# Two cross-attentions, a self-attention and an MLP with conditioned layer norms

A Trainium2 kernel in Tile, and a series of changes to it. Each change is traced through the code, then its result is given.

The inputs are float32 with B = 8 batches, N = 512 tokens (NT = 4) and a context of S = 77 tokens; the residual of every batch stays in SBUF in `xres`. Each attention phase walks over (batch, feature chunk) units: `scores` makes softmax probabilities for a unit (in `self_phase`, for one token tile of a unit), and `outputs` transposes the previous ones on TensorE, multiplies them by the values into a PSUM tile `po`, and evacuates that into an `oT` tile. `Filler` is a first-in-first-out queue of generators (`queries`, `project`, `prelude`, `values`) whose matmuls `pump` slips between those transposes. Inside the attention phases `tc.manual_schedule(engines={ENG.PE})` keeps TensorE in the order written, while VectorE and ScalarE evacuate PSUM and GpSimd updates the residual. Tiles of one tag share a fixed number of slots, and a new tile waits until every reader of an older one has finished.

## The inputs

The reference program's inputs, by name, type and shape:

~~~text
x: float32 [8, 512, 512]
ctx_1024: float32 [8, 77, 512]
cond_1024: float32 [8, 512]
L0_xcond_Wq: float32 [512, 512]
L0_xcond_bq: float32 [512]
L0_xcond_Wkv: float32 [512, 1024]
L0_xcond_bkv: float32 [1024]
L0_xcond_Wp: float32 [512, 512]
L0_xcond_bp: float32 [512]
L0_xcond_Wss_q: float32 [512, 1024]
L0_xcond_bss_q: float32 [1024]
L0_xcond_Wss_kv: float32 [512, 1024]
L0_xcond_bss_kv: float32 [1024]
L1_xcond_W_mod: float32 [512, 3072]
L1_xcond_b_mod: float32 [3072]
L1_xcond_W_qkv: float32 [512, 1536]
L1_xcond_b_qkv: float32 [1536]
L1_xcond_W_proj: float32 [512, 512]
L1_xcond_b_proj: float32 [512]
L1_xcond_W_qc: float32 [512, 512]
L1_xcond_b_qc: float32 [512]
L1_xcond_W_kvc: float32 [512, 1024]
L1_xcond_b_kvc: float32 [1024]
L1_xcond_W_cproj: float32 [512, 512]
L1_xcond_b_cproj: float32 [512]
L1_xcond_W_mlp1: float32 [512, 2048]
L1_xcond_b_mlp1: float32 [2048]
L1_xcond_W_mlp2: float32 [2048, 512]
L1_xcond_b_mlp2: float32 [512]
~~~

## The kernel

This version passes the check below.

~~~python
from collections import deque
from contextlib import ExitStack
from itertools import islice
import concourse.bass as bass
import concourse.tile as tile
from concourse import mybir
from concourse.bass import ts
from concourse.masks import make_identity
from concourse._compat import with_exitstack
F32 = mybir.dt.float32
I32 = mybir.dt.int32
AF = mybir.ActivationFunctionType
ALU = mybir.AluOpType
AX = mybir.AxisListType
PSUM = bass.MemoryType.PSUM
ENG = mybir.EngineType
P = 128
H = 512
KC = H // P
NH = 16
HD = H // NH
SCALE = HD ** -0.5
RSQRT_SEED = float(0x5F3759DF)
class Filler:
    def __init__(self):
        self.q = deque()
        self.done = set()
        self.credit = 0.0
        self.left = 0
        self.rate = 0.0
    def add(self, key, gen, n=4):
        self.q.append((key, gen))
        self.left += n
    def pace(self, slots):
        self.rate = self.left / slots
    def step(self):
        while self.q:
            key, gen = self.q[0]
            try:
                next(gen)
                self.left -= 1
                return True
            except StopIteration:
                self.done.add(key)
                self.q.popleft()
        return False
    def pump(self):
        self.credit += self.rate
        while self.credit >= 1.0:
            self.credit -= 1.0
            if not self.step():
                self.credit = 0.0
                return
    def need(self, key):
        while key not in self.done:
            assert self.q, key
            if not self.step():
                break
        assert key in self.done, key
    def drain(self):
        while self.step():
            pass
@with_exitstack
def tile_pixart_block(ctx: ExitStack, tc: tile.TileContext, a: dict, out: bass.AP):
    nc = tc.nc
    x, ctx_in, cond = a["x"], a["ctx_1024"], a["cond_1024"]
    B, N, _ = x.shape
    S = ctx_in.shape[1]
    NT = N // P
    MLP = a["L1_xcond_W_mlp1"].shape[1]
    MC = MLP // P
    const = ctx.enter_context(tc.tile_pool(name="const", bufs=1))
    xpool = ctx.enter_context(tc.tile_pool(name="xres", bufs=1))
    wpool = ctx.enter_context(tc.tile_pool(name="weights", bufs=5))
    rowp = ctx.enter_context(tc.tile_pool(name="rows", bufs=2))
    small = ctx.enter_context(tc.tile_pool(name="small", bufs=4))
    def load_w(name, u, rows=False, pool=wpool):
        t = pool.tile([P, KC, H], F32, tag="w", name=f"w_{name}_{u}")
        w = a[name]
        src = w[ts(u, H), :] if rows else w[:, ts(u, H)]
        nc.sync.dma_start(out=t, in_=src.rearrange("(k p) f -> p k f", p=P))
        return t
    def load_row(name, u, tag, parts=P):
        t = rowp.tile([parts, H], F32, tag=tag, bufs=1 if tag == "bv" else 2, name=f"row_{name}_{u}")
        nc.sync.dma_start(out=t, in_=a[name][ts(u, H)].partition_broadcast(parts))
        return t
    ident = const.tile([P, P], F32, name="ident")
    make_identity(nc, ident)
    sel = const.tile([B, B, P], F32, name="sel")
    nc.vector.tensor_copy(sel, ident[:B, :B].unsqueeze(2).to_broadcast([B, B, P]))
    col_names = [
        ("L0_xcond_bss_q", 8), ("L0_xcond_bss_kv", 8), ("L1_xcond_b_mod", 24),
        ("L0_xcond_bq", 4), ("L0_xcond_bkv", 8), ("L1_xcond_b_qkv", 12),
        ("L1_xcond_b_qc", 4), ("L1_xcond_b_kvc", 8), ("L1_xcond_b_mlp1", MC),
    ]
    col_at, n_cols = {}, 0
    for name, n in col_names:
        col_at[name] = n_cols
        n_cols += n
    bcol = const.tile([P, n_cols], F32, name="bcol")
    mod_q = const.tile([P, 8, B], F32, name="mod_q")
    mod_kv = const.tile([P, 8, B], F32, name="mod_kv")
    mod_l1 = const.tile([P, 24, B], F32, name="mod_l1")
    csT = const.tile([P, KC, B], F32, name="csT")
    gate_a = const.tile([B, H], F32, name="gate_a")
    gate_m = const.tile([B, H], F32, name="gate_m")
    def bias_cols(name, n=1, at=0):
        c = col_at[name] + at
        return bcol[:, c : c + n]
    def mod_unit(wname, bname, u, dst, psp, tag, gate=None, plus_one=False):
        w = load_w(wname, u)
        ps = psp.tile([P, H], F32, tag=tag, name=f"mod_ps_{wname}_{u}")
        if gate is not None:
            for k in range(KC):
                nc.tensor.matmul(
                    ps[:B, :], lhsT=csT[:, k, :], rhs=w[:, k, :],
                    start=(k == 0), stop=(k == KC - 1),
                )
            b_row = load_row(bname, u, "bv", parts=B)
            nc.vector.tensor_tensor(gate, ps[:B, :], b_row, ALU.add)
            return
        for j in range(KC):
            for k in range(KC):
                nc.tensor.matmul(
                    ps[:, j * B : (j + 1) * B], lhsT=w[:, k, ts(j, P)], rhs=csT[:, k, :],
                    start=(k == 0), stop=(k == KC - 1),
                )
        d = dst[:, KC * u : KC * (u + 1), :]
        nc.vector.tensor_tensor(
            d,
            ps[:, : KC * B].rearrange("p (j b) -> p j b", b=B),
            bias_cols(bname, KC, KC * u).unsqueeze(2).to_broadcast([P, KC, B]),
            ALU.add,
        )
        if plus_one:
            nc.vector.tensor_scalar(d, d, 1.0, None, ALU.add)
    xr = [None] * B
    with tc.tile_pool(name="setup", bufs=1) as sp, tc.tile_pool(
        name="setup_ps", bufs=2, space=PSUM
    ) as spp:
        c_sb = sp.tile([B, H], F32, name="c_sb")
        nc.sync.dma_start(out=c_sb, in_=cond)
        brow = sp.tile([n_cols, P], F32, name="brow")
        for name, n in col_names:
            at = col_at[name]
            nc.sync.dma_start(
                out=brow[at : at + n, :],
                in_=a[name][0 : n * P].rearrange("(c p) -> c p", p=P),
            )
        cs = sp.tile([B, H], F32, name="cs")
        nc.scalar.activation(cs, c_sb, AF.Silu)
        bp = spp.tile([P, H], F32, tag="ps", name="bcol_ps")
        nc.tensor.transpose(bp[:, :n_cols], brow, ident[:n_cols, :n_cols])
        nc.vector.tensor_copy(bcol, bp[:, :n_cols])
        for name in ("L0_xcond_bq", "L1_xcond_b_qkv", "L1_xcond_b_qc"):
            nc.vector.tensor_scalar(
                bias_cols(name, KC), bias_cols(name, KC), SCALE, None, ALU.mult
            )
        cp = spp.tile([P, H], F32, tag="ps", name="csT_ps")
        for k in range(KC):
            nc.tensor.transpose(cp[:, k * B : (k + 1) * B], cs[:, ts(k, P)], ident[:B, :B])
        nc.vector.tensor_copy(csT.rearrange("p k b -> p (k b)"), cp[:, : KC * B])
        mod_unit("L0_xcond_Wss_kv", "L0_xcond_bss_kv", 0, mod_kv, spp, "ps", plus_one=True)
        mod_unit("L0_xcond_Wss_kv", "L0_xcond_bss_kv", 1, mod_kv, spp, "ps")
        mod_unit("L0_xcond_Wss_q", "L0_xcond_bss_q", 0, mod_q, spp, "ps", plus_one=True)
        mod_unit("L0_xcond_Wss_q", "L0_xcond_bss_q", 1, mod_q, spp, "ps")
        for b in range(B):
            xr[b] = xpool.tile([P, NT, H], F32, name=f"x_{b}")
            nc.sync.dma_start(out=xr[b], in_=x[b].rearrange("(t p) d -> p t d", p=P))
            if b == 0:
                w_l0 = [load_w("L0_xcond_Wkv", 0), load_w("L0_xcond_Wkv", 1),
                        load_w("L0_xcond_Wq", 0), load_w("L0_xcond_Wp", 0)]
    def ln_stats(tiles, rows, eps, nm):
        n = len(tiles)
        mv = small.tile([P, NT, 2], F32, tag="mv", name=f"mv_{nm}")
        for i, t in enumerate(tiles):
            st = small.tile([P, 6], F32, tag="st", name=f"st_{nm}_{i}")
            nc.vector.bn_stats(st[:rows], t)
            nc.vector.bn_aggr(mv[:rows, i, :], st[:rows])
        v = small.tile([P, NT], F32, tag="ln_v", name=f"lnv_{nm}")
        y = small.tile([P, NT], F32, tag="ln_y", name=f"lny_{nm}")
        t = small.tile([P, NT], F32, tag="ln_t", name=f"lnt_{nm}")
        v, y, t = v[:rows, :n], y[:rows, :n], t[:rows, :n]
        nc.vector.tensor_scalar(v, mv[:rows, :n, 1], eps, None, ALU.add)
        nc.vector.tensor_scalar(
            y.bitcast(I32), v.bitcast(I32), -0.5, RSQRT_SEED, ALU.mult, ALU.add
        )
        nc.vector.tensor_scalar(v, v, -0.5, None, ALU.mult)
        for _ in range(4):
            nc.vector.tensor_tensor(t, y, y, ALU.mult)
            nc.vector.tensor_tensor(t, t, v, ALU.mult)
            nc.vector.scalar_tensor_tensor(y, t, 1.5, y, ALU.add, ALU.mult)
        return mv, y
    def normalise(dst, src, mv, y, i, rows):
        nc.vector.tensor_scalar(
            dst, src, mv[:rows, i, 0:1], y[:, i : i + 1], ALU.subtract, ALU.mult
        )
    def ln_T(b, eps, nm, pool, psp, res, scale=None, shift=None, bufs=5):
        xb = xr[b]
        mv, y = ln_stats([xb[:, t, :] for t in range(NT)], P, eps, f"{nm}{b}")
        xh = pool.tile([P, NT, H], F32, tag="xh", bufs=1, name=f"xh_{nm}{b}")
        for t in range(NT):
            normalise(xh[:, t, :], xb[:, t, :], mv, y, t, P)
        for k in range(KC):
            pt = psp.tile([P, H], F32, tag="t", name=f"lnT_ps_{nm}{b}_{k}")
            for t in range(NT):
                nc.tensor.transpose(pt[:, ts(t, P)], xh[:, t, ts(k, P)], ident)
            o = pool.tile([P, N], F32, tag="xnT", bufs=bufs, name=f"xnT_{nm}{b}_{k}")
            if scale is None:
                nc.scalar.copy(o, pt)
            else:
                nc.scalar.activation(
                    o, pt, AF.Identity, bias=shift[:, k, b : b + 1], scale=scale[:, k, b : b + 1]
                )
            res.append(o)
            yield
    def mm_T(ps, w, j, xT):
        for k in range(KC):
            nc.tensor.matmul(
                ps, lhsT=w[:, k, ts(j, P)], rhs=xT[k], start=(k == 0), stop=(k == KC - 1)
            )
            yield
    def mm_N(ps, w, xT, cols):
        for k in range(KC):
            nc.tensor.matmul(
                ps, lhsT=xT[k][:, cols], rhs=w[:, k, :], start=(k == 0), stop=(k == KC - 1)
            )
            yield
    def run(gen):
        for _ in gen:
            pass
    def add_residual(b, t, ps, b_row, gate, pool, nm):
        tmp = pool.tile([P, H], F32, tag="res", bufs=2, name=f"res_{nm}{b}_{t}")
        nc.vector.tensor_tensor(tmp, ps, b_row, ALU.add)
        if gate is not None:
            nc.gpsimd.tensor_tensor(tmp, tmp, gate, ALU.mult)
        nc.gpsimd.tensor_tensor(xr[b][:, t, :], xr[b][:, t, :], tmp, ALU.add)
    def gate_rows(gate, b, pool, psp, nm):
        ps = psp.tile([P, H], F32, tag="m", name=f"gate_ps_{nm}{b}")
        nc.tensor.matmul(ps, lhsT=sel[:, b, :], rhs=gate, start=True, stop=True)
        g = pool.tile([P, H], F32, tag="gate", bufs=1, name=f"gate_{nm}{b}")
        nc.scalar.copy(g, ps)
        return g
    with tc.tile_pool(name="ps_s", bufs=2, space=PSUM) as ps_s, tc.tile_pool(
        name="ps_m", bufs=2, space=PSUM
    ) as ps_m:
        def cross_phase(nm, eps, w, names, modulated, work, stack, between=None):
            w_k, w_v, w_q, w_o = w
            bq, bkv, bo_row = names
            R = B * S
            HB = R // 2
            kT = work.tile([P, KC, R], F32, tag="ckT", bufs=1, name=f"ckT_{nm}")
            vs = work.tile([S, B, H], F32, tag="cv", bufs=1, name=f"cv_{nm}")
            prep = tc.alloc_tile_pool(name=f"prep_{nm}", bufs=2)
            cT = prep.tile([P, KC, R], F32, tag="cT", bufs=1, name=f"cT_{nm}")
            for b in range(B):
                cx = prep.tile([S, H], F32, tag="cx", bufs=2, name=f"cx_{nm}{b}")
                nc.sync.dma_start(out=cx, in_=ctx_in[b])
                mv, y = ln_stats([cx], S, eps, f"c{nm}{b}")
                normalise(cx, cx, mv, y, 0, S)
                pt = ps_m.tile([P, H], F32, tag="t", name=f"cT_ps_{nm}{b}")
                for k in range(KC):
                    nc.tensor.transpose(pt[:, ts(k, S)], cx[:, ts(k, P)], ident[:S, :S])
                for k in range(KC):
                    d = cT[:, k, ts(b, S)]
                    if modulated:
                        nc.vector.tensor_scalar(
                            d, pt[:, ts(k, S)],
                            mod_kv[:, k, b : b + 1], mod_kv[:, KC + k, b : b + 1],
                            ALU.mult, ALU.add,
                        )
                if not modulated:
                    nc.vector.tensor_copy(
                        cT[:, :, ts(b, S)], pt[:, : KC * S].rearrange("p (k s) -> p k s", s=S)
                    )
                pv = ps_m.tile([P, H], F32, tag="m", name=f"cv_ps_{nm}{b}")
                for k in range(KC):
                    nc.tensor.matmul(
                        pv[:S, :], lhsT=cT[:, k, ts(b, S)], rhs=w_v[:, k, :],
                        start=(k == 0), stop=(k == KC - 1),
                    )
                nc.scalar.copy(vs[:, b, :], pv[:S, :])
            for j in range(KC):
                for g in range(2):
                    pk = ps_m.tile([P, H], F32, tag="m", name=f"ckT_ps_{nm}{j}_{g}")
                    for k in range(KC):
                        nc.tensor.matmul(
                            pk[:, :HB], lhsT=w_k[:, k, ts(j, P)], rhs=cT[:, k, ts(g, HB)],
                            start=(k == 0), stop=(k == KC - 1),
                        )
                    nc.scalar.activation(
                        kT[:, j, ts(g, HB)], pk[:, :HB], AF.Identity, bias=bias_cols(bkv, 1, j)
                    )
            prep.release()
            work = stack.enter_context(tc.tile_pool(name=f"work_{nm}", bufs=2))
            fill = Filler()
            st = [dict(xT=[], q={}, o=[]) for _ in range(B)]
            def queries(b, fc):
                pq = ps_m.tile([P, H], F32, tag="m", name=f"q_ps_{nm}{b}_{fc}")
                yield from mm_T(pq, w_q, fc, st[b]["xT"])
                qT = work.tile([P, N], F32, tag="qT", bufs=2, name=f"qT_{nm}{b}_{fc}")
                nc.scalar.activation(
                    qT, pq, AF.Identity, bias=bias_cols(bq, 1, fc), scale=SCALE
                )
                st[b]["q"][fc] = qT
            def project(b, t):
                pr = ps_m.tile([P, H], F32, tag="m", name=f"proj_ps_{nm}{b}_{t}")
                yield from mm_N(pr, w_o, st[b]["o"], ts(t, P))
                add_residual(b, t, pr, bo_row, None, work, nm)
                if t == NT - 1 and between is not None:
                    between(b)
            def scores(b, fc):
                nmf = f"{nm}{b}_{fc}"
                qT = st[b]["q"].pop(fc)
                sc = [ps_s.tile([P, 2, H], F32, tag="s", name=f"s_{nmf}_{i}") for i in range(2)]
                for t in range(NT):
                    for h in range(4):
                        nc.tensor.matmul(
                            sc[h // 2][:, h % 2, ts(t, S)],
                            lhsT=qT[ts(h, HD), ts(t, P)], rhs=kT[ts(h, HD), fc, ts(b, S)],
                            start=True, stop=True,
                        )
                ps = []
                for i in range(2):
                    sv = sc[i][:, :, : NT * S].rearrange("p r (t s) -> p r t s", s=S)
                    mx = small.tile([P, 2, NT], F32, tag="mx", name=f"mx_{nmf}_{i}")
                    nc.vector.tensor_reduce(mx, sv, AX.X, ALU.max)
                    p = work.tile([P, 2, NT, S], F32, tag="p", bufs=4, name=f"p_{nmf}_{i}")
                    nc.vector.tensor_tensor(
                        p, sv, mx.unsqueeze(3).to_broadcast([P, 2, NT, S]), ALU.subtract
                    )
                    nc.scalar.activation(p, p, AF.Exp)
                    sm = small.tile([P, 2, NT], F32, tag="sums", name=f"sm_{nmf}_{i}")
                    nc.vector.tensor_reduce(sm, p, AX.X, ALU.add)
                    nc.vector.reciprocal(sm, sm)
                    nc.vector.tensor_tensor(
                        p, p, sm.unsqueeze(3).to_broadcast([P, 2, NT, S]), ALU.mult
                    )
                    ps.append(p)
                return ps
            def outputs(b, fc, ps):
                nmf = f"{nm}{b}_{fc}"
                pTs = []
                for h in range(4):
                    if h % 2 == 0:
                        pTs.append(
                            work.tile([S, 2, H], F32, tag="pT", bufs=2, name=f"pT_{nmf}_{h}")
                        )
                    pp = ps_m.tile([P, H], F32, tag="t", name=f"pT_ps_{nmf}_{h}")
                    for t in range(NT):
                        nc.tensor.transpose(pp[:S, ts(t, P)], ps[h // 2][:, h % 2, t, :], ident)
                    nc.scalar.copy(pTs[-1][:, h % 2, :], pp[:S, :])
                    fill.pump()
                po = ps_m.tile([P, H], F32, tag="m", name=f"o_ps_{nmf}")
                for h in range(4):
                    nc.tensor.matmul(
                        po[ts(h, HD), :],
                        lhsT=vs[:, b, fc * P + h * HD : fc * P + (h + 1) * HD],
                        rhs=pTs[h // 2][:, h % 2, :],
                        start=True, stop=True,
                    )
                o = work.tile([P, H], F32, tag="oT", bufs=7, name=f"oT_{nmf}")
                nc.vector.tensor_scalar(o, po, bias_cols(bkv, 1, KC + fc), None, ALU.add)
                st[b]["o"].append(o)
            def prelude(b):
                if modulated:
                    return ln_T(
                        b, eps, nm, work, ps_m, st[b]["xT"], mod_q[:, 0:KC, :], mod_q[:, KC:, :]
                    )
                return ln_T(b, eps, nm, work, ps_m, st[b]["xT"])
            units = [(b, fc) for b in range(B) for fc in range(KC)]
            run(prelude(0))
            run(queries(0, 0))
            fill.done.add(("q", 0, 0))
            before, ln = None, {}
            for n, (b, fc) in enumerate(units):
                fill.need(("q", b, fc))
                now = (b, fc, scores(b, fc))
                if n + 1 < len(units):
                    fill.add(("q", *units[n + 1]), queries(*units[n + 1]))
                if b > 0:
                    fill.add(("o", b - 1, fc), project(b - 1, fc))
                if fc in (1, 2) and b + 1 < B:
                    ln[b + 1] = ln.get(b + 1) or prelude(b + 1)
                    fill.add(("ln", b + 1, fc), islice(ln[b + 1], KC // 2), 2)
                fill.rate = 1.0
                if before is not None:
                    outputs(*before)
                fill.drain()
                before = now
            fill.drain()
            outputs(*before)
            for t in range(NT):
                run(project(B - 1, t))
        def self_phase(w, bo_row, work):
            w_q, w_k, w_v, w_o = w
            fill = Filler()
            st = [dict(xT=[], v=[], o=[], qk={}) for _ in range(B)]
            def prelude(b):
                return ln_T(
                    b, 1e-6, "a", work, ps_m, st[b]["xT"],
                    mod_l1[:, KC : 2 * KC, :], mod_l1[:, 0:KC, :],
                )
            def values(b, t):
                pv = ps_m.tile([P, H], F32, tag="m", name=f"v_ps_{b}_{t}")
                yield from mm_N(pv, w_v, st[b]["xT"], ts(t, P))
                vt = work.tile([P, H], F32, tag="v", bufs=8, name=f"v_{b}_{t}")
                nc.scalar.copy(vt, pv)
                st[b]["v"].append(vt)
            def queries_keys(b, fc):
                pq = ps_m.tile([P, H], F32, tag="m", name=f"q_ps_a{b}_{fc}")
                yield from mm_T(pq, w_q, fc, st[b]["xT"])
                qT = work.tile([P, N], F32, tag="qT", bufs=2, name=f"qT_a{b}_{fc}")
                nc.scalar.activation(
                    qT, pq, AF.Identity, bias=bias_cols("L1_xcond_b_qkv", 1, fc), scale=SCALE
                )
                pk = ps_m.tile([P, H], F32, tag="m", name=f"k_ps_a{b}_{fc}")
                yield from mm_T(pk, w_k, fc, st[b]["xT"])
                kT = work.tile([P, N], F32, tag="kT", bufs=2, name=f"kT_a{b}_{fc}")
                nc.scalar.activation(
                    kT, pk, AF.Identity, bias=bias_cols("L1_xcond_b_qkv", 1, KC + fc)
                )
                st[b]["qk"][fc] = (qT, kT)
            def project(b, t):
                if t == 0:
                    st[b]["g"] = gate_rows(gate_a, b, work, ps_m, "a")
                pr = ps_m.tile([P, H], F32, tag="m", name=f"proj_ps_a{b}_{t}")
                yield from mm_N(pr, w_o, st[b]["o"], ts(t, P))
                add_residual(b, t, pr, bo_row, st[b]["g"], work, "a")
            def scores(b, fc, t):
                nmt = f"a{b}_{fc}_{t}"
                qT, kT = st[b]["qk"][fc]
                sc = [ps_s.tile([P, 2, H], F32, tag="s", name=f"s_{nmt}_{i}") for i in range(2)]
                for h in range(4):
                    nc.tensor.matmul(
                        sc[h // 2][:, h % 2, :],
                        lhsT=qT[ts(h, HD), ts(t, P)], rhs=kT[ts(h, HD), :],
                        start=True, stop=True,
                    )
                ps = []
                for i in range(2):
                    mx = small.tile([P, 2], F32, tag="nmx", name=f"nmx_{nmt}_{i}")
                    nc.vector.tensor_reduce(mx, sc[i], AX.X, ALU.max, negate=True)
                    sm = small.tile([P, 2], F32, tag="sums", name=f"sm_{nmt}_{i}")
                    p = work.tile([P, 2, H], F32, tag="p", bufs=4, name=f"p_{nmt}_{i}")
                    for r in range(2):
                        nc.scalar.activation(
                            p[:, r, :], sc[i][:, r, :], AF.Exp, bias=mx[:, r : r + 1],
                            accum_out=sm[:, r : r + 1],
                        )
                    nc.vector.reciprocal(sm, sm)
                    for r in range(2):
                        nc.vector.tensor_scalar(
                            p[:, r, :], p[:, r, :], sm[:, r : r + 1], None, ALU.mult
                        )
                    ps.append(p)
                return ps
            def outputs(b, fc, t, ps, po):
                nmt = f"a{b}_{fc}_{t}"
                v = st[b]["v"]
                pTs = []
                for h in range(4):
                    if h % 2 == 0:
                        pTs.append(
                            work.tile([P, 2, H], F32, tag="pT", bufs=3, name=f"pT_{nmt}_{h}")
                        )
                    pp = ps_m.tile([P, H], F32, tag="t", name=f"pT_ps_{nmt}_{h}")
                    for k in range(NT):
                        nc.tensor.transpose(pp[:, ts(k, P)], ps[h // 2][:, h % 2, ts(k, P)], ident)
                    if h % 2 == 0:
                        nc.scalar.copy(pTs[-1][:, 0, :], pp)
                    else:
                        nc.vector.tensor_copy(pTs[-1][:, 1, :], pp)
                    fill.pump()
                for k in range(NT):
                    for h in range(4):
                        nc.tensor.matmul(
                            po[ts(h, HD), ts(t, P)],
                            lhsT=v[k][:, fc * P + h * HD : fc * P + (h + 1) * HD],
                            rhs=pTs[h // 2][:, h % 2, ts(k, P)],
                            start=(k == 0), stop=(k == NT - 1),
                        )
                if t == NT - 1:
                    o = work.tile([P, H], F32, tag="oT", bufs=5, name=f"oT_a{b}_{fc}")
                    nc.vector.tensor_scalar(
                        o, po, bias_cols("L1_xcond_b_qkv", 1, 2 * KC + fc), None, ALU.add
                    )
                    st[b]["o"].append(o)
            def queue(b, fc):
                if fc < KC - 1:
                    fill.add(("qk", b, fc + 1), queries_keys(b, fc + 1), 8)
                    if fc == 2 and b + 1 < B:
                        fill.add(("ln", b + 1), prelude(b + 1))
                elif b + 1 < B:
                    fill.add(("qk", b + 1, 0), queries_keys(b + 1, 0), 8)
                if fc < 2 and b > 0:
                    for t in (2 * fc, 2 * fc + 1):
                        fill.add(("o", b - 1, t), project(b - 1, t))
                if fc == 2 and b + 1 < B:
                    fill.add(("v", b + 1, 0), values(b + 1, 0))
                if fc == 3 and b + 1 < B:
                    for t in (1, 2, 3):
                        fill.add(("v", b + 1, t), values(b + 1, t))
            run(prelude(0))
            run(queries_keys(0, 0))
            for t in range(NT):
                run(values(0, t))
                fill.done.add(("v", 0, t))
            fill.done.add(("qk", 0, 0))
            before = None
            for b in range(B):
                for fc in range(KC):
                    queue(b, fc)
                    po = None
                    for t in range(NT):
                        if t == 0:
                            fill.need(("qk", b, fc))
                        ps = scores(b, fc, t)
                        fill.pace(4 * (NT - t))
                        if before is not None:
                            if before[:3] == (b, 0, 0):
                                fill.need(("v", b, NT - 1))
                            outputs(*before)
                        if t == 0:
                            po = ps_m.tile([P, H], F32, tag="m", name=f"o_ps_a{b}_{fc}")
                        before = (b, fc, t, ps, po)
            fill.drain()
            outputs(*before)
            for t in range(NT):
                run(project(B - 1, t))
        def later_modulation(b):
            args = [
                dict(plus_one=False), dict(plus_one=True), dict(gate=gate_a),
                dict(plus_one=False), dict(plus_one=True), dict(gate=gate_m),
            ]
            if b < len(args):
                mod_unit("L1_xcond_W_mod", "L1_xcond_b_mod", b, mod_l1, ps_m, "m", **args[b])
        with tc.tile_pool(name="kv_x", bufs=1) as kv, ExitStack() as stack:
            stack.enter_context(tc.manual_schedule(engines={ENG.PE}))
            bo = load_row("L0_xcond_bp", 0, "bo")
            names = ("L0_xcond_bq", "L0_xcond_bkv", bo)
            cross_phase("x", 1e-5, w_l0, names, True, kv, stack, later_modulation)
        with tc.tile_pool(name="work_a", bufs=2) as work, tc.manual_schedule(engines={ENG.PE}):
            w_l1 = [load_w("L1_xcond_W_qkv", u) for u in range(3)] + [load_w("L1_xcond_W_proj", 0)]
            self_phase(w_l1, load_row("L1_xcond_b_proj", 0, "bo"), work)
        with tc.tile_pool(name="kv_c", bufs=1) as kv, ExitStack() as stack:
            stack.enter_context(tc.manual_schedule(engines={ENG.PE}))
            w_c = [load_w("L1_xcond_W_kvc", 0), load_w("L1_xcond_W_kvc", 1),
                   load_w("L1_xcond_W_qc", 0), load_w("L1_xcond_W_cproj", 0)]
            bo = load_row("L1_xcond_b_cproj", 0, "bo")
            names = ("L1_xcond_b_qc", "L1_xcond_b_kvc", bo)
            cross_phase("c", 1e-6, w_c, names, False, kv, stack)
        w_m1 = [load_w("L1_xcond_W_mlp1", u) for u in range(MC // KC)]
    w_m2 = [load_w("L1_xcond_W_mlp2", 0, rows=True)]
    bo_row = load_row("L1_xcond_b_mlp2", 0, "bo")
    with tc.tile_pool(name="mlp", bufs=2) as mlp, tc.tile_pool(
        name="mlp_w", bufs=MC // KC - 1
    ) as mlp_w, tc.tile_pool(
        name="ps_mlp", bufs=4, space=PSUM
    ) as ps_p:
        w_m2 += [
            load_w("L1_xcond_W_mlp2", u, rows=True, pool=mlp_w) for u in range(1, MC // KC)
        ]
        def prelude(b):
            res = []
            run(ln_T(
                b, 1e-6, "m", mlp, ps_p, res,
                mod_l1[:, 4 * KC : 5 * KC, :], mod_l1[:, 3 * KC : 4 * KC, :], bufs=4,
            ))
            return res
        xT = prelude(0)
        for b in range(B):
            hT = []
            for j in range(MC):
                ph = ps_p.tile([P, H], F32, tag="m", name=f"h_ps_{b}_{j}")
                run(mm_T(ph, w_m1[j // KC], j % KC, xT))
                ht = mlp.tile([P, N], F32, tag="hT", bufs=MC + 1, name=f"hT_{b}_{j}")
                nc.scalar.activation(
                    ht, ph, AF.Gelu_apprx_tanh, bias=bias_cols("L1_xcond_b_mlp1", 1, j)
                )
                hT.append(ht)
            g = gate_rows(gate_m, b, mlp, ps_p, "m")
            if b + 1 < B:
                xT = prelude(b + 1)
            for t in range(NT):
                py = ps_p.tile([P, H], F32, tag="m", name=f"y_ps_{b}_{t}")
                for j in range(MC):
                    nc.tensor.matmul(
                        py, lhsT=hT[j][:, ts(t, P)], rhs=w_m2[j // KC][:, j % KC, :],
                        start=(j == 0), stop=(j == MC - 1),
                    )
                add_residual(b, t, py, bo_row, g, mlp, "m")
                nc.sync.dma_start(out=out[b, ts(t, P), :], in_=xr[b][:, t, :])
_INS = [
    "x", "ctx_1024", "cond_1024",
    "L0_xcond_Wq", "L0_xcond_bq", "L0_xcond_Wkv", "L0_xcond_bkv", "L0_xcond_Wp", "L0_xcond_bp",
    "L0_xcond_Wss_q", "L0_xcond_bss_q", "L0_xcond_Wss_kv", "L0_xcond_bss_kv",
    "L1_xcond_W_mod", "L1_xcond_b_mod", "L1_xcond_W_qkv", "L1_xcond_b_qkv",
    "L1_xcond_W_proj", "L1_xcond_b_proj", "L1_xcond_W_qc", "L1_xcond_b_qc",
    "L1_xcond_W_kvc", "L1_xcond_b_kvc", "L1_xcond_W_cproj", "L1_xcond_b_cproj",
    "L1_xcond_W_mlp1", "L1_xcond_b_mlp1", "L1_xcond_W_mlp2", "L1_xcond_b_mlp2",
]
def kernel(**inputs):
    import numpy as _np
    import concourse.bacc as _bacc
    import concourse.tile as _tile
    from concourse import mybir as _mybir
    from concourse.bass_utils import run_bass_kernel_spmd as _run
    nc = _bacc.Bacc("TRN2", target_bir_lowering=False, num_devices=1)
    arrays, args = {}, {}
    for name in _INS:
        v = _np.ascontiguousarray(inputs[name])
        arrays[f"in_{name}_dram"] = v
        args[name] = nc.dram_tensor(
            f"in_{name}_dram", v.shape, _mybir.dt.from_np(v.dtype), kind="ExternalInput"
        ).ap()
    shape = arrays["in_x_dram"].shape
    out = nc.dram_tensor("out_0_dram", shape, _mybir.dt.float32, kind="ExternalOutput").ap()
    with _tile.TileContext(nc) as tc:
        tile_pixart_block(tc, args, out)
    r = _run(nc, [arrays], core_ids=[0])
    return r.results[0]["out_0_dram"]
~~~

## The check

Each version is built for the chip and then run in the instruction-level simulator with its race detector on. The run must end, and the outputs must be finite and agree with the reference within bounds. A version can fail by a data race (a PSUM bank conflict among them), a semaphore race, a deadlock, NaN or inf, wrong values, a read of memory that it has not written, or a refusal by the build. The simulator fills memory that was never written with NaN and refuses most reads of bytes that still belong to an earlier tile. Tile gives a tile its slot at its first write; tiles of one tag take their slots in the order in which the code first writes them, while other ready work may be reordered; a deadlock over slots is found when the kernel is built.

## Change 1, to the kernel above

This one passes the check and is taken as given; some later changes start from it.

~~~diff
--- before.py
+++ after.py
@@ -1,6 +1,5 @@
 from collections import deque
 from contextlib import ExitStack
-from itertools import islice
 import concourse.bass as bass
 import concourse.tile as tile
 from concourse import mybir
@@ -26,26 +25,20 @@
         self.q = deque()
         self.done = set()
         self.credit = 0.0
-        self.left = 0
-        self.rate = 0.0
-    def add(self, key, gen, n=4):
+    def add(self, key, gen):
         self.q.append((key, gen))
-        self.left += n
-    def pace(self, slots):
-        self.rate = self.left / slots
     def step(self):
         while self.q:
             key, gen = self.q[0]
             try:
                 next(gen)
-                self.left -= 1
                 return True
             except StopIteration:
                 self.done.add(key)
                 self.q.popleft()
         return False
-    def pump(self):
-        self.credit += self.rate
+    def pump(self, n):
+        self.credit += n
         while self.credit >= 1.0:
             self.credit -= 1.0
             if not self.step():
@@ -350,7 +343,7 @@
                     for t in range(NT):
                         nc.tensor.transpose(pp[:S, ts(t, P)], ps[h // 2][:, h % 2, t, :], ident)
                     nc.scalar.copy(pTs[-1][:, h % 2, :], pp[:S, :])
-                    fill.pump()
+                    fill.pump(1)
                 po = ps_m.tile([P, H], F32, tag="m", name=f"o_ps_{nmf}")
                 for h in range(4):
                     nc.tensor.matmul(
@@ -372,21 +365,20 @@
             run(prelude(0))
             run(queries(0, 0))
             fill.done.add(("q", 0, 0))
-            before, ln = None, {}
+            before = None
             for n, (b, fc) in enumerate(units):
                 fill.need(("q", b, fc))
                 now = (b, fc, scores(b, fc))
                 if n + 1 < len(units):
                     fill.add(("q", *units[n + 1]), queries(*units[n + 1]))
-                if b > 0:
-                    fill.add(("o", b - 1, fc), project(b - 1, fc))
-                if fc in (1, 2) and b + 1 < B:
-                    ln[b + 1] = ln.get(b + 1) or prelude(b + 1)
-                    fill.add(("ln", b + 1, fc), islice(ln[b + 1], KC // 2), 2)
-                fill.rate = 1.0
+                if fc == 2 and b + 1 < B:
+                    fill.add(("ln", b + 1), prelude(b + 1))
                 if before is not None:
                     outputs(*before)
-                fill.drain()
+                if b > 0 and fc < 2:
+                    for t in (2 * fc, 2 * fc + 1):
+                        fill.add(("o", b - 1, t), project(b - 1, t))
+                fill.pump(5)
                 before = now
             fill.drain()
             outputs(*before)
@@ -471,7 +463,7 @@
                         nc.scalar.copy(pTs[-1][:, 0, :], pp)
                     else:
                         nc.vector.tensor_copy(pTs[-1][:, 1, :], pp)
-                    fill.pump()
+                    fill.pump(1.0625)
                 for k in range(NT):
                     for h in range(4):
                         nc.tensor.matmul(
@@ -488,11 +480,11 @@
                     st[b]["o"].append(o)
             def queue(b, fc):
                 if fc < KC - 1:
-                    fill.add(("qk", b, fc + 1), queries_keys(b, fc + 1), 8)
+                    fill.add(("qk", b, fc + 1), queries_keys(b, fc + 1))
                     if fc == 2 and b + 1 < B:
                         fill.add(("ln", b + 1), prelude(b + 1))
                 elif b + 1 < B:
-                    fill.add(("qk", b + 1, 0), queries_keys(b + 1, 0), 8)
+                    fill.add(("qk", b + 1, 0), queries_keys(b + 1, 0))
                 if fc < 2 and b > 0:
                     for t in (2 * fc, 2 * fc + 1):
                         fill.add(("o", b - 1, t), project(b - 1, t))
@@ -516,7 +508,6 @@
                         if t == 0:
                             fill.need(("qk", b, fc))
                         ps = scores(b, fc, t)
-                        fill.pace(4 * (NT - t))
                         if before is not None:
                             if before[:3] == (b, 0, 0):
                                 fill.need(("v", b, NT - 1))
~~~

## Change 2, on top of change 1

~~~diff
--- before.py
+++ after.py
@@ -369,16 +369,15 @@
             for n, (b, fc) in enumerate(units):
                 fill.need(("q", b, fc))
                 now = (b, fc, scores(b, fc))
+                if fc == 2 and b + 1 < B:
+                    fill.add(("ln", b + 1), prelude(b + 1))
                 if n + 1 < len(units):
                     fill.add(("q", *units[n + 1]), queries(*units[n + 1]))
-                if fc == 2 and b + 1 < B:
-                    fill.add(("ln", b + 1), prelude(b + 1))
                 if before is not None:
                     outputs(*before)
-                if b > 0 and fc < 2:
-                    for t in (2 * fc, 2 * fc + 1):
-                        fill.add(("o", b - 1, t), project(b - 1, t))
-                fill.pump(5)
+                if b > 0:
+                    fill.add(("o", b - 1, fc), project(b - 1, fc))
+                fill.pump(4)
                 before = now
             fill.drain()
             outputs(*before)
@@ -454,7 +453,7 @@
                 for h in range(4):
                     if h % 2 == 0:
                         pTs.append(
-                            work.tile([P, 2, H], F32, tag="pT", bufs=3, name=f"pT_{nmt}_{h}")
+                            work.tile([P, 2, H], F32, tag="pT", bufs=4, name=f"pT_{nmt}_{h}")
                         )
                     pp = ps_m.tile([P, H], F32, tag="t", name=f"pT_ps_{nmt}_{h}")
                     for k in range(NT):
~~~

In `cross_phase` the change queues `prelude(b + 1)` ahead of the next `queries`, queues one projection per unit and pumps four steps; in `self_phase` it gives `pT` four slots. Two things are to be checked: whether seven `oT` slots last until `project(b - 1, 3)` has read its tiles, and whether five `xnT` slots let `prelude(b + 1)` finish ahead of `queries(b, 3)`.

One projection enters per unit, after `outputs`. Unit (b, 3) ends with the first matmul of `project(b - 1, 3)` (in the last batch, with all four); the first three pumps of `outputs(b, 3)` issue the rest, ahead of its `po` matmuls. The eighth `oT` write therefore finds a slot.

In unit (0, 2) the four pumps of `outputs(0, 1)` trace `prelude(1)` before `queries(0, 3)`. Step k = 0 takes the fifth `xnT` slot. Steps k = 1 and 2 wait for tiles that `queries(0, 3)` still reads, and their `pt` tiles fill both `t` slots. The last head's transposes then block TensorE ahead of `queries(0, 3)`: a circle.

The pool size is met earlier, while the kernel is traced; slots are handed out only on leaving `with _tile.TileContext(nc) as tc:`. `work_a` holds, in KiB, `xh` 8, `xnT` 10, `v` 16, `qT` 4, `kT` 4, `gate` 2, `p` 16, `pT` 16, `oT` 10, `res` 4: 90. Outside stand `xres` 64, `weights` 40, `rows` 6, `sel`, `ident` and gates 8.5, modulation 1.25: 119.75. The Trainium skill, "SBUF — State Buffer", gives about 208 usable, so about 88 remain.

Verdict: the build refuses it.

Result: the version was refused by the build.

~~~text
ValueError: Not enough space for pool "work_a" with 90 kb per partition, max_allocated=0 in MemoryType.SB. There was 86.59375 kb per partition left
  Pool allocated at kernel.py:533
  line 610, in kernel: tile_pixart_block(tc, args, out)
~~~

## Change 3, to the kernel above

~~~diff
--- before.py
+++ after.py
@@ -249,12 +249,11 @@
             bq, bkv, bo_row = names
             R = B * S
             HB = R // 2
+            cT = work.tile([P, KC, R], F32, tag="cT", bufs=1, name=f"cT_{nm}")
             kT = work.tile([P, KC, R], F32, tag="ckT", bufs=1, name=f"ckT_{nm}")
             vs = work.tile([S, B, H], F32, tag="cv", bufs=1, name=f"cv_{nm}")
-            prep = tc.alloc_tile_pool(name=f"prep_{nm}", bufs=2)
-            cT = prep.tile([P, KC, R], F32, tag="cT", bufs=1, name=f"cT_{nm}")
             for b in range(B):
-                cx = prep.tile([S, H], F32, tag="cx", bufs=2, name=f"cx_{nm}{b}")
+                cx = work.tile([S, H], F32, tag="cx", bufs=2, name=f"cx_{nm}{b}")
                 nc.sync.dma_start(out=cx, in_=ctx_in[b])
                 mv, y = ln_stats([cx], S, eps, f"c{nm}{b}")
                 normalise(cx, cx, mv, y, 0, S)
@@ -291,8 +290,6 @@
                     nc.scalar.activation(
                         kT[:, j, ts(g, HB)], pk[:, :HB], AF.Identity, bias=bias_cols(bkv, 1, j)
                     )
-            prep.release()
-            work = stack.enter_context(tc.tile_pool(name=f"work_{nm}", bufs=2))
             fill = Filler()
             st = [dict(xT=[], q={}, o=[]) for _ in range(B)]
             def queries(b, fc):
~~~

The change removes the `prep` and inner `work` pools of `cross_phase`, so that `cT`, `cx` and all later `work` tiles of the phase come from the pool passed in, `kv_x` or `kv_c`. Two things are to be checked: whether that pool fits in SBUF with `cT` and `cx` held through the whole phase, and whether every tile tag drawn from it still has the slots it needs.

`cT` is `[P, KC, R]` with R = 8 · 77 = 616, so 9.625 KiB per partition, and two `cx` slots take 4 KiB. The removed `prep.release()` returned those 13.625 KiB before the inner `work` pool opened. In one pool everything counts together, in KiB: `cT` 9.625, `ckT` 9.625, `cv` 16, `cx` 4, `xh` 8, `xnT` 10, `qT` 4, `p` 9.625, `pT` 8, `oT` 14, `res` 4. That is 96.875.

Outside it stand `xres` with 64, `weights` with 40, `rows` with 6, and `sel`, `ident` and the two gates with 8.5: 118.5 before the smaller constants. The Trainium skill, "SBUF — State Buffer", puts usable space at about 208 KiB per partition, so fewer than 90 remain. The pool `kv_x` has no room, and `kv_c` would ask for the same amount later.

Every `tile` call drawn from the pool names its own `bufs`, such as `bufs=5` for `xnT` and `bufs=7` for `oT`, so the pool's `bufs=1` shortens no tag. The slots are sufficient; the bytes are not, and the build cannot place `kv_x`.

Verdict: the build refuses it.

Result: the version was refused by the build.

~~~text
ValueError: Not enough space for pool "kv_x" with 96.875 kb per partition, max_allocated=0 in MemoryType.SB. There was 86.59375 kb per partition left
  Pool allocated at kernel.py:535
  line 617, in kernel: tile_pixart_block(tc, args, out)
~~~

## Change 4, on top of change 1

~~~diff
--- before.py
+++ after.py
@@ -74,7 +74,7 @@
         nc.sync.dma_start(out=t, in_=src.rearrange("(k p) f -> p k f", p=P))
         return t
     def load_row(name, u, tag, parts=P):
-        t = rowp.tile([parts, H], F32, tag=tag, bufs=1 if tag == "bv" else 2, name=f"row_{name}_{u}")
+        t = rowp.tile([parts, H], F32, tag=tag, name=f"row_{name}_{u}")
         nc.sync.dma_start(out=t, in_=a[name][ts(u, H)].partition_broadcast(parts))
         return t
     ident = const.tile([P, P], F32, name="ident")
@@ -188,7 +188,7 @@
         nc.vector.tensor_scalar(
             dst, src, mv[:rows, i, 0:1], y[:, i : i + 1], ALU.subtract, ALU.mult
         )
-    def ln_T(b, eps, nm, pool, psp, res, scale=None, shift=None, bufs=5):
+    def ln_T(b, eps, nm, pool, psp, res, scale=None, shift=None, bufs=8):
         xb = xr[b]
         mv, y = ln_stats([xb[:, t, :] for t in range(NT)], P, eps, f"{nm}{b}")
         xh = pool.tile([P, NT, H], F32, tag="xh", bufs=1, name=f"xh_{nm}{b}")
@@ -237,17 +237,16 @@
     with tc.tile_pool(name="ps_s", bufs=2, space=PSUM) as ps_s, tc.tile_pool(
         name="ps_m", bufs=2, space=PSUM
     ) as ps_m:
-        def cross_phase(nm, eps, w, names, modulated, work, stack, between=None):
+        def cross_phase(nm, eps, w, names, modulated, work, between=None):
             w_k, w_v, w_q, w_o = w
             bq, bkv, bo_row = names
             R = B * S
             HB = R // 2
+            cT = work.tile([P, KC, R], F32, tag="cT", bufs=1, name=f"cT_{nm}")
             kT = work.tile([P, KC, R], F32, tag="ckT", bufs=1, name=f"ckT_{nm}")
             vs = work.tile([S, B, H], F32, tag="cv", bufs=1, name=f"cv_{nm}")
-            prep = tc.alloc_tile_pool(name=f"prep_{nm}", bufs=2)
-            cT = prep.tile([P, KC, R], F32, tag="cT", bufs=1, name=f"cT_{nm}")
             for b in range(B):
-                cx = prep.tile([S, H], F32, tag="cx", bufs=2, name=f"cx_{nm}{b}")
+                cx = work.tile([S, H], F32, tag="cx", bufs=2, name=f"cx_{nm}{b}")
                 nc.sync.dma_start(out=cx, in_=ctx_in[b])
                 mv, y = ln_stats([cx], S, eps, f"c{nm}{b}")
                 normalise(cx, cx, mv, y, 0, S)
@@ -284,8 +283,6 @@
                     nc.scalar.activation(
                         kT[:, j, ts(g, HB)], pk[:, :HB], AF.Identity, bias=bias_cols(bkv, 1, j)
                     )
-            prep.release()
-            work = stack.enter_context(tc.tile_pool(name=f"work_{nm}", bufs=2))
             fill = Filler()
             st = [dict(xT=[], q={}, o=[]) for _ in range(B)]
             def queries(b, fc):
@@ -337,7 +334,7 @@
                 for h in range(4):
                     if h % 2 == 0:
                         pTs.append(
-                            work.tile([S, 2, H], F32, tag="pT", bufs=2, name=f"pT_{nmf}_{h}")
+                            work.tile([S, 2, H], F32, tag="pT", bufs=4, name=f"pT_{nmf}_{h}")
                         )
                     pp = ps_m.tile([P, H], F32, tag="t", name=f"pT_ps_{nmf}_{h}")
                     for t in range(NT):
@@ -352,7 +349,7 @@
                         rhs=pTs[h // 2][:, h % 2, :],
                         start=True, stop=True,
                     )
-                o = work.tile([P, H], F32, tag="oT", bufs=7, name=f"oT_{nmf}")
+                o = work.tile([P, H], F32, tag="oT", bufs=8, name=f"oT_{nmf}")
                 nc.vector.tensor_scalar(o, po, bias_cols(bkv, 1, KC + fc), None, ALU.add)
                 st[b]["o"].append(o)
             def prelude(b):
@@ -369,16 +366,15 @@
             for n, (b, fc) in enumerate(units):
                 fill.need(("q", b, fc))
                 now = (b, fc, scores(b, fc))
+                if fc == 2 and b + 1 < B:
+                    fill.add(("ln", b + 1), prelude(b + 1))
                 if n + 1 < len(units):
                     fill.add(("q", *units[n + 1]), queries(*units[n + 1]))
-                if fc == 2 and b + 1 < B:
-                    fill.add(("ln", b + 1), prelude(b + 1))
                 if before is not None:
                     outputs(*before)
-                if b > 0 and fc < 2:
-                    for t in (2 * fc, 2 * fc + 1):
-                        fill.add(("o", b - 1, t), project(b - 1, t))
-                fill.pump(5)
+                if b > 0:
+                    fill.add(("o", b - 1, fc), project(b - 1, fc))
+                fill.pump(4)
                 before = now
             fill.drain()
             outputs(*before)
@@ -454,7 +450,7 @@
                 for h in range(4):
                     if h % 2 == 0:
                         pTs.append(
-                            work.tile([P, 2, H], F32, tag="pT", bufs=3, name=f"pT_{nmt}_{h}")
+                            work.tile([P, 2, H], F32, tag="pT", bufs=4, name=f"pT_{nmt}_{h}")
                         )
                     pp = ps_m.tile([P, H], F32, tag="t", name=f"pT_ps_{nmt}_{h}")
                     for k in range(NT):
@@ -526,21 +522,19 @@
             ]
             if b < len(args):
                 mod_unit("L1_xcond_W_mod", "L1_xcond_b_mod", b, mod_l1, ps_m, "m", **args[b])
-        with tc.tile_pool(name="kv_x", bufs=1) as kv, ExitStack() as stack:
-            stack.enter_context(tc.manual_schedule(engines={ENG.PE}))
+        with tc.tile_pool(name="work_x", bufs=2) as work, tc.manual_schedule(engines={ENG.PE}):
             bo = load_row("L0_xcond_bp", 0, "bo")
-            names = ("L0_xcond_bq", "L0_xcond_bkv", bo)
-            cross_phase("x", 1e-5, w_l0, names, True, kv, stack, later_modulation)
+            cross_phase(
+                "x", 1e-5, w_l0, ("L0_xcond_bq", "L0_xcond_bkv", bo), True, work, later_modulation
+            )
         with tc.tile_pool(name="work_a", bufs=2) as work, tc.manual_schedule(engines={ENG.PE}):
             w_l1 = [load_w("L1_xcond_W_qkv", u) for u in range(3)] + [load_w("L1_xcond_W_proj", 0)]
             self_phase(w_l1, load_row("L1_xcond_b_proj", 0, "bo"), work)
-        with tc.tile_pool(name="kv_c", bufs=1) as kv, ExitStack() as stack:
-            stack.enter_context(tc.manual_schedule(engines={ENG.PE}))
+        with tc.tile_pool(name="work_c", bufs=2) as work, tc.manual_schedule(engines={ENG.PE}):
             w_c = [load_w("L1_xcond_W_kvc", 0), load_w("L1_xcond_W_kvc", 1),
                    load_w("L1_xcond_W_qc", 0), load_w("L1_xcond_W_cproj", 0)]
             bo = load_row("L1_xcond_b_cproj", 0, "bo")
-            names = ("L1_xcond_b_qc", "L1_xcond_b_kvc", bo)
-            cross_phase("c", 1e-6, w_c, names, False, kv, stack)
+            cross_phase("c", 1e-6, w_c, ("L1_xcond_b_qc", "L1_xcond_b_kvc", bo), False, work)
         w_m1 = [load_w("L1_xcond_W_mlp1", u) for u in range(MC // KC)]
     w_m2 = [load_w("L1_xcond_W_mlp2", 0, rows=True)]
     bo_row = load_row("L1_xcond_b_mlp2", 0, "bo")
~~~

The change merges each cross phase's pools into one, raises the slot counts of `bv`, `xnT`, `oT` and `pT`, and queues `prelude(b + 1)` before `queries` with one projection per unit. Two things are to be checked: whether eight `xnT` and eight `oT` slots cover every tile still to be read in the new order, and whether the enlarged pools fit in SBUF beside `xres` and `weights`.

`prelude(b + 1)` writes four `xnT` tiles while the four of batch b still wait for `queries(b, 3)`: eight tiles in eight slots, so no evacuation waits. For `oT`, four tiles of batch b - 1 and three of batch b make seven before `outputs(b, 3)` writes the eighth. That tile has the eighth slot, and the pumps ahead of its `po` have already issued `project(b - 1, 3)`.

`cross_phase` now draws from `work_x` all the tiles that it took from `kv_x`, `prep` and its inner pool. In KiB per partition: `cT` and `ckT` 9.625 each, `cv` 16, `cx` 4, `xh` 8, `xnT` 16, `qT` 4, `p` 9.625, `pT` 16, `oT` 16, `res` 4. The sum is 112.875.

Outside stand `xres` 64, `weights` 40, `rows` 8 now that `bv` takes the pool's two slots, and `sel`, `ident` and gates 8.5: 120.5. The Trainium skill, "SBUF — State Buffer", gives about 208 usable, which leaves under 88. `work_a`, with eight `xnT` and four `pT` slots, comes to 96 and would not fit either, but `work_x` is opened first and is refused first.

Verdict: the build refuses it.

Result: the version was refused by the build.

~~~text
ValueError: Not enough space for pool "work_x" with 112.875 kb per partition, max_allocated=0 in MemoryType.SB. There was 84.59375 kb per partition left
  Pool allocated at kernel.py:525
  line 605, in kernel: tile_pixart_block(tc, args, out)
~~~

## Change 5, to the kernel above

~~~diff
--- before.py
+++ after.py
@@ -359,7 +359,7 @@
                         rhs=pTs[h // 2][:, h % 2, :],
                         start=True, stop=True,
                     )
-                o = work.tile([P, H], F32, tag="oT", bufs=7, name=f"oT_{nmf}")
+                o = work.tile([P, H], F32, tag="oT", bufs=5, name=f"oT_{nmf}")
                 nc.vector.tensor_scalar(o, po, bias_cols(bkv, 1, KC + fc), None, ALU.add)
                 st[b]["o"].append(o)
             def prelude(b):
~~~

The change lowers the slot count of `oT` in `cross_phase` from seven to five and leaves the order of the work as it was. Two things are to be checked: whether `project(b - 1, 3)` reads the previous batch's `oT` tiles before `outputs(b, 1)` needs a slot, and whether each `po` in `ps_m` can be evacuated without waiting on later TensorE work.

`project(b - 1, fc)` is queued in unit (b, fc) behind the next `queries`. Except in the last unit, which has no next queries, the four pumps inside `outputs` go to those queries, so `fill.drain()` traces the projection after the unit's `outputs`. `project(0, 3)` comes at the end of unit (1, 3), after `outputs(1, 2)`, and reads all four `oT` tiles of batch 0. Those four and the tile of `outputs(1, 0)` fill five slots. In unit (1, 2) `outputs(1, 1)` writes a sixth, which must wait for the first matmul of `project(0, 3)`.

Tag `m` has two slots, and a `po` leaves its slot only through the `tensor_scalar` into `o`. The `po` of (1, 1) therefore stays in one. TensorE goes on in written order through `project(0, 2)` and `queries(2, 0)`, whose tiles pass through the other slot and are evacuated.

`outputs(1, 2)` then puts its `po` in that second slot, and its `oT`, the seventh, must follow the sixth. Next, `pr` of `project(0, 3)` needs an `m` slot. Both are held by `po` tiles waiting for `oT` slots that only `project(0, 3)` can free, so the circle is closed.

Verdict: it deadlocks.

Result: the version deadlocked.

~~~text
DeadlockException: Deadlock detected!
Tile row_L1_xcond_b_mod_5_3520 (needed by I-3521, InstDMACopy from kernel.py::85) is waiting for a slot of tag 'bv' of pool 'rows' (bufs=1); all of that tag's slots are held by row_L1_xcond_b_mod_2_2269.
Tile row_L1_xcond_b_cproj_0_13998 (needed by I-13999, InstDMACopy from kernel.py::85) is waiting for a slot of tag 'bo' of pool 'rows' (bufs=2); all of that tag's slots are held by row_L0_xcond_bp_0_235, row_L1_xcond_b_proj_0_3933.
Tile w_L1_xcond_W_mod_3_2672 (needed by I-2673, InstDMACopy from kernel.py::81) is waiting for a slot of tag 'w' of pool 'weights' (bufs=5); all of that tag's slots are held by w_L0_xcond_Wp_0_206, w_L0_xcond_Wq_0_204, w_L1_xcond_W_mod_0_1421, w_L1_xcond_W_mod_1_1841, w_L1_xcond_W_mod_2_2262.
[cut]
~~~

## Change 6, on top of change 1

~~~diff
--- before.py
+++ after.py
@@ -375,10 +375,9 @@
                     fill.add(("ln", b + 1), prelude(b + 1))
                 if before is not None:
                     outputs(*before)
-                if b > 0 and fc < 2:
-                    for t in (2 * fc, 2 * fc + 1):
-                        fill.add(("o", b - 1, t), project(b - 1, t))
-                fill.pump(5)
+                if b > 0:
+                    fill.add(("o", b - 1, fc), project(b - 1, fc))
+                fill.pump(4)
                 before = now
             fill.drain()
             outputs(*before)
~~~

In `cross_phase` the change queues one projection of the previous batch in every unit, in place of two in each of the first two, and pumps four steps instead of five. Two things are to be checked: whether `project(b - 1, 3)` releases an `oT` slot before `outputs(b, 3)` writes the eighth tile, and whether `queries(b, 3)` still precedes `prelude(b + 1)` over the five `xnT` slots.

`oT` has seven slots: four tiles of batch b - 1, then those of `outputs(b, 0)`, `outputs(b, 1)` and `outputs(b, 2)`, fill them exactly. `project(b - 1, 3)` is queued in unit (b, 3), behind the next batch's first `queries`. In unit (b + 1, 0), `fill.need(("q", b, fc))` ends those queries, and the same `step()` goes on to the first matmul of `project(b - 1, 3)`. The first three pumps of `outputs(b, 3)` issue the other three, ahead of that call's `po` matmuls. All four tiles of batch b - 1 have then been read by earlier TensorE work, so the eighth `oT` gets a slot. In the last batch `fill.drain()` completes the projection before `outputs(*before)`.

In unit (b, 2) `queries(b, 3)` is still added before `prelude(b + 1)`, and `step()` always takes `self.q[0]`. All four matmuls of `queries(b, 3)` precede the prelude's transposes on TensorE. The prelude's first `xnT` takes the fifth slot, and its next three take slots whose last readers are those earlier matmuls, so no `t` tile is held up.

Verdict: it passes the check.

Result: the version passed the check.
